# A change to a kernel

A Trainium2 kernel in raw Bass. Each change is traced through the code before it is run; then its result is given, and at the end why.

## The inputs

From the reference program:

~~~python
kernel_name = 'mk_recurrent_d2_jaxref_r8_dc5f8d'
~~~

The reference program's inputs, by name, type and shape:

~~~text
L0_attn_x: float32 [2, 1024, 128]
L0_attn_WQ: float32 [128, 128]
L0_attn_WK: float32 [128, 128]
L0_attn_WV: float32 [128, 128]
L0_attn_WO: float32 [128, 128]
L0_ffn_gate: float32 [128, 8]
L0_ffn_experts_w1: float32 [8, 128, 512]
L0_ffn_experts_w2: float32 [8, 512, 128]
L0_ffn_experts_w3: float32 [8, 128, 512]
L1_attn_W_omega: float32 [128, 128]
L1_attn_b_omega: float32 [128]
L1_attn_log_scale: float32 [128]
L1_attn_ln_gamma: float32 [512]
L1_attn_ln_beta: float32 [512]
L1_attn_W1: float32 [256, 512]
L1_attn_b1: float32 [256]
L1_attn_W2: float32 [128, 256]
L1_attn_b2: float32 [128]
L1_ffn_router_w: float32 [128, 8]
L1_ffn_w0_kernel: float32 [8, 128, 688]
L1_ffn_w1_kernel: float32 [8, 128, 688]
L1_ffn_wo_kernel: float32 [8, 688, 128]
~~~

## The kernel

This version passes the check below. Parts that the changes do not touch are left out, as marked.

~~~python
from contextlib import ExitStack
import numpy as np
import concourse.bass as bass
from concourse import mybir
ALU = mybir.AluOpType
ACT = mybir.ActivationFunctionType
F32 = mybir.dt.float32
BF16 = mybir.dt.bfloat16
I32 = mybir.dt.int32
I16 = mybir.dt.int16
AX_X = mybir.AxisListType.X
P = 128
B, S, D = 2, 1024, 128
T = B * S
NT = T // P
H, DK = 16, 8
HG = 4
NG = B * (H // HG)
QT = S // P
# ... lines 20 to 45 left out
def heads_of(j, n):
    if n > 256:
        return (j,)
    if n > 128:
        return (j, j + 1) if j % 2 == 0 else ()
    return tuple(range(HG)) if j == 0 else ()
STAGES = [(half, kt) for half in range(2) for kt in range(QT // 2 * half + QT // 2)]
NS = len(STAGES)
def exp_steps(stage):
    half, kt = STAGES[stage]
    heads = [heads_of(j, 512 - max(0, P * kt - 512 * half)) for j in range(HG)]
    return [("exp", stage, h) for h in heads if h]
def max_steps(g, i):
    steps = []
    for j in range(HG):
        for half in range(2 if i >= QT // 2 else 1):
            heads = heads_of(j, min(512, (i + 1) * P - 512 * half))
            if heads:
                steps.append(("p1", g, heads, i, half))
    return steps
def exp_units(stages):
    return sum(len(exp_steps(r)) for r in range(stages))
EXP_UNITS = exp_units(NS)
TALL = 96
CHOICE_STEPS = 13
# ... lines 71 to 85 stand in the diff
        return []
    if turn < CHOICE_STEPS:
        return [("choice",)]
# ... lines 89 to 131 stand in the diff
    out_t = out.rearrange("b (n p) d -> p (b n) d", p=P)
    qscr = nc.dram_tensor("q_parts", (P, 3, T), BF16, kind="Internal").ap()
    kscr = nc.dram_tensor("k_parts", (P, 3, 3, T), BF16, kind="Internal").ap()
    xs0 = nc.dram_tensor("slots0", (NB0 * P, ROW), F32, kind="Internal").ap()
    dest1 = nc.dram_tensor("dest1", (SLOTS1 + 2 * T, 1), I32, kind="Internal").ap()
    ys = [nc.dram_tensor("results0", (2 * T + NB0 * P, D), F32, kind="Internal").ap(),
          nc.dram_tensor("results1", (2 * T + SLOTS1, D), F32, kind="Internal").ap()]
    with ExitStack() as ctx:
        def sb(name, shape, dt=F32):
            return ctx.enter_context(nc.sbuf_tensor(name, shape, dt))
        def sem(name):
            return ctx.enter_context(nc.semaphore(name))
        C = sb("C", [P, C_W])
        ident = C[:, C_ID:C_ID + P]
        bc = sb("bc", [P, 4, P], BF16)
        ident_b, upper_b, before_b, ones_b = (bc[:, i, :] for i in range(4))
        ones_d = sb("ones_d", [P, P])
        ones_f = sb("ones_f", [P, P])
        idt = sb("idt", [P, 2 * NT], I32)
        rows = [sb("rows_a", [P, NT, ROW]), sb("rows_b", [P, NT, ROW])]
        xn = rows[0][:, :, 0:D]
        shared = sb("shared", [P, T])
        xnT = shared[:, :]
# ... lines 155 to 171 left out
        QK = region(0, 12288, BF16).rearrange("p (s j o t) -> p s j o t", s=3, j=HG, o=2)
        Pr = region(12288, 8192).rearrange("p (s j t) -> p s j t", s=4, j=HG)
# ... lines 174 to 177 left out
        spread_w = region(23808, HG * KR, BF16).rearrange("p (w j r) -> p w j r", w=2, j=HG)
        V = region(20480, NT * H * 9).rearrange("p (n h d) -> p n h d", n=NT, h=H)
        OT = region(22784, 1024)
        mrow = region(23808, 1024, BF16).rearrange("p (s t) -> p s t", s=2)
        MP = region(24832, 1024, BF16).rearrange("p (s m c) -> p s m c", s=2, m=32)
# ... lines 183 to 186 left out
        mpart = sb("mpart", [P, 32, 2])
        msm = sb("msm", [P, 4, 32])
        rc = sb("rc", [P, 4, HG])
# ... lines 190 to 214 left out
              [region(13824 + s * 2144 + 2 * H1, HT * D).rearrange("p (k d) -> p k d", k=HT)] for s in range(2)]
        hT1 = region(18112, 2 * HT * 512).rearrange("p (s k c) -> p s k c", s=2, k=HT)
        act1 = region(24256, 1024).rearrange("p (s c) -> p s c", s=2)
        assert 24256 + 1024 <= AW
        XT1 = region(6144, E * 512).rearrange("p (e g c) -> p e g c", e=E, g=G1)
        yb1 = region(0, 4 * 512).rearrange("p (s m d) -> p s m d", s=4, m=4)
        oh = region(18112, 8 * 512).rearrange("p (n c) -> p n c", n=8)
        iota = region(25280, 512)
        dest = region(25792, E * 4, I32)
        sums = shared[:, 0:1024].rearrange("p (a t) -> p a t", a=2)
        vecs = sb("vecs", [P, 16])
        ctxT = region(A2, 8192).rearrange("p (c t) -> p c t", c=4)
        tmpA = region(A2 + 8192, 2048)
        tmpB = region(A2 + 10240, 2048)
        cosT = region(A2 + 12288, 2048)
        sinT = region(A2 + 14336, 2048)
        h1g = region(A2 + 8192, 4096).rearrange("p (o t) -> p o t", o=2)
        banks = ctx.enter_context(nc.psum_tensor("banks", [P, 8, 512], F32))
        psE = banks[:, 0:4, :].rearrange("p (s a) c -> p s (a c)", s=2)
        psM = banks[:, 4:6, :]
        psO = banks[:, 6:8, :].rearrange("p a c -> p (a c)")
        ring_e = [banks[:, i, :] for i in range(3)]
        ring_m = [banks[:, 3 + i, :] for i in range(4)]
# ... lines 238 to 244 stand in the diff
            rb_sb h1_ps h1_pre h1_act h2_ps s1_done out_done dve_chain route_op gates_exp gates_d v_ones
# ... lines 246 to 251 stand in the diff
        xb_in = [sem(f"xb_in{i}") for i in range(XB0)]
        yb_out = [sem(f"yb_out{i}") for i in range(YB0)]
        ld_y = [sem(f"ld_y_{i}") for i in range(2)]
        ld_y1 = [sem(f"ld_y1_{i}") for i in range(2)]
        w_in = [sem(f"w_in{i}") for i in range(2)]
        wo_in = [sem(f"wo_in{i}") for i in range(2)]
        y1_out = [sem(f"y1_out{i}") for i in range(4)]
        block = ctx.enter_context(nc.Block())
        def chain(eng, name):
            count = [0]
            def link(ins):
                count[0] += 1
                ins.then_inc(Z[name], 1)
                eng.wait_ge(Z[name], count[0])
            return link
        def over_tiles(a):
            return a.unsqueeze(1).to_broadcast([P, NT, E])
        def over_experts(a):
            return a.unsqueeze(2).to_broadcast([P, NT, E])
        @block.sync
        def _(sp):
            for b in range(B):
                sp.dma_start(x_in[:, QT * b:QT * b + QT, :], x_t[:, QT * b:QT * b + QT, :]).then_inc(ld_x[b], 16)
# ... lines 275 to 280 left out
            sp.dma_start(region(23808, HG * KR, I16)[0:3 * HG * DK, :], spread_rows[0:3 * HG * DK, :]).then_inc(Z["ld_spread"], 16)
# ... lines 282 to 284 left out
            def store_parts(b):
                cols = slice(b * S, (b + 1) * S)
                sp.wait_ge(Z["rem_done"], 4 * (b + 1))
                sp.dma_start(qscr[:, :, cols], parts_q[:, :, cols]).then_inc(qk_store[b], 16)
                for a in range(3):
                    sp.dma_start(kscr[:, a, :, cols], parts_k[:, :, cols]).then_inc(qk_store[b], 16)
            def load_group(g):
                b, hq = divmod(g, H // HG)
                slot = g % 3
                if g < 3 or g == H // HG:
                    sp.wait_ge(qk_store[b], 64)
                if g >= 3:
                    sp.wait_ge(Z["e_ready"], EXP_UNITS * (g - 2))
                sp.dma_start(QK[0:KR, slot, :, 1, :],
                             bass.AP(kscr.tensor, HG * hq * KR * T + b * S,
                                     [[T, KR], [KR * T, HG], [1, S]])).then_inc(slot_in[slot], 16)
                for j in range(HG):
                    sp.dma_start(QK[0:KR, slot, j, 0, :],
                                 bass.AP(qscr.tensor, (HG * hq + j) * DK * 3 * T + b * S,
                                         [[T, 3 * DK], [0, 3], [1, S]])).then_inc(slot_in[slot], 16)
            def load_block(c, j):
                sp.dma_start(xb0[:, c, :], xs0[bass.ds(j * P, P), :]).then_inc(xb_in[c], 16)
            store_parts(0)
            load_group(1)
            store_parts(1)
            zero_rows = region(0, 12288, I16).rearrange("p (s m t) -> p s m t", s=3, t=S)
            for s in range(3):
# ... lines 312 to 322 stand in the diff
                    sp.dma_start(xs0, pad_rows).then_inc(Z["pads_in"], 16)
                elif g == 1:
                    sp.dma_start(w1_sb.rearrange("p (e i) -> p e i", e=E), w1.rearrange("e h i -> h e i")).then_inc(Z["ld_moe0"], 16)
                elif g == 2:
                    sp.dma_start(w3_sb.rearrange("p (e i) -> p e i", e=E), w3.rearrange("e h i -> h e i")).then_inc(Z["ld_moe0"], 16)
                elif g == 3:
                    sp.dma_start(w2_sb.rearrange("p (e k h) -> p e k h", e=E, k=4),
                                 w2.rearrange("e (k p) h -> p e k h", p=P)).then_inc(Z["ld_moe0"], 16)
                elif g == 4:
                    sp.dma_start(dest1[0:SLOTS1, :].rearrange("(p j) o -> p (j o)", p=P), ids[:, 2 * NT:4 * NT]).then_inc(Z["pads1_in"], 16)
                elif g == 5:
                    sp.dma_start(ys[1][0:2 * T, :], pad_rows[0:2 * T, 0:D]).then_inc(Z["pads1_in"], 16)
                elif g == 7:
                    sp.wait_ge(Z["scattered"], 16 * 2 * NT)
                    for c in range(XB0):
                        load_block(c, c)
            sp.wait_ge(Z["pv_done"], NG * NS)
            sp.dma_start(x1, x_t).then_inc(Z["ld_posr"], 16)
            sp.dma_start(pscale, bass.AP(pos_rows.tensor, 0, [[0, P], [1, S]])).then_inc(Z["ld_L1"], 16)
            sp.dma_start(rpos, bass.AP(pos_rows.tensor, S, [[0, P], [1, S]])).then_inc(Z["ld_L1"], 16)
            sp.dma_start(iota, bass.AP(pos_rows.tensor, 2 * S, [[0, P], [1, 512]])).then_inc(Z["ld_L1"], 16)
            sp.dma_start(WomT_sb, WomT).then_inc(Z["ld_L1"], 16)
            sp.dma_start(W1g, W1T.rearrange("(c p) o -> p c o", p=P)).then_inc(Z["ld_L1"], 16)
# ... lines 346 to 358 left out
            for c in range(2):
                tiles = slice(8 * c, 8 * c + 8)
                sp.dma_start(ya[:, tiles, :], ys[0][c * S:(c + 1) * S, :].rearrange("(n p) d -> p n d", p=P)).then_inc(ld_y[c], 16)
                sp.dma_start(yb[:, tiles, :], ys[0][T + c * S:T + (c + 1) * S, :].rearrange("(n p) d -> p n d", p=P)).then_inc(ld_y[c], 16)
            def load_expert(e):
# ... lines 364 to 366 left out
                for w, k in enumerate((w0k, w1k)):
# ... lines 368 to 381 left out
            for c in range(2):
                tiles = slice(8 * c, 8 * c + 8)
                sp.dma_start(ya[:, tiles, :], ys[1][c * S:(c + 1) * S, :].rearrange("(n p) d -> p n d", p=P)).then_inc(ld_y1[c], 16)
                sp.dma_start(yb[:, tiles, :], ys[1][T + c * S:T + (c + 1) * S, :].rearrange("(n p) d -> p n d", p=P)).then_inc(ld_y1[c], 16)
# ... lines 386 to 390 left out
        def _(pool):
            pool.memset(V, 1.0).then_inc(Z["v_ones"], 1)
            pool.memset(mpart[:, :, :], -BIG).then_inc(Z["mem_set"], 1)
            pool.memset(MP, 0.0).then_inc(Z["mem_set"], 1)
            def scatter_rows():
                for a in range(2):
                    for n in range(NT):
                        pool.wait_ge(Z["e_ready"], SCATTER_AT + 4 * (NT * a + n))
# ... lines 399 to 409 left out
            pool.wait_ge(Z["sel_ps"], 4 * HG)
            for s in range(3):
                if s:
                    pool.wait_ge(Z["tall_set"], 2 * s)
                pool.memset(QK[TALL:P, s, :, 1, :], 1.0).then_inc(Z["tall_set"], 1)
                pool.wait_ge(Z["tall_set"], 2 * s + 1)
                pool.memset(QK[TALL:P, s, :, 0, :], 0.0).then_inc(Z["tall_set"], 1)
# ... lines 417 to 438 left out
        def _(act):
# ... lines 440 to 442 left out
            for b in range(B):
                act.wait_ge(Z["sqrt0_in"], b + 1)
                act.activation(rstd[:, 1, QT * b:QT * b + QT], rstd[:, 0, QT * b:QT * b + QT], ACT.Sqrt).then_inc(Z["sqrt0_out"], 1)
            act.wait_ge(Z["v_ones"], 1)
            def spread_out(copy, u):
                w, half, j = u // 2 % 2, u % 2, u // 4
                act.wait_ge(Z["sel_ps"], u + 1)
                return copy(QK[0:KR, 0, j, w, 512 * half:512 * half + 512], banks[0:KR, SPREAD_BANK[u % 4], :])
            def across_copy(c):
                act.wait_ge(Z["xT_ps"], c + 1)
                act.copy(xnT[:, 512 * c:512 * c + 512], psM[:, 0, :]).then_inc(Z["xT_sb"], 1)
            across_copy(0)
            for c in range(4):
                cols = slice(512 * c, 512 * c + 512)
                for v in (2 * c, 2 * c + 1):
                    part = (parts_q, parts_k)[v % 2]
                    act.wait_ge(Z["proj_ps"], v + 1)
                    act.copy(part[:, 0, cols], psE[:, v % 2, 0:512]).then_inc(Z["p1_done"], 1)
                if c < 3:
                    across_copy(c + 1)
                for v in (2 * c, 2 * c + 1):
                    part = (parts_q, parts_k)[v % 2]
                    act.wait_ge(Z["r_done"], v + 1)
                    act.copy(part[:, 1, cols], rem[:, v % 2, :]).then_inc(Z["p2_done"], 1)
                act.wait_ge(Z["v_ps"], c + 1)
                act.copy(V[:, 4 * c:4 * c + 4, :, 0:DK],
                         psM[:, 1, :].rearrange("p (n h d) -> p n h d", n=4, h=H)).then_inc(Z["v_sb"], 1)
            for u in range(0, 4 * HG, 2):
                spread_out(act.copy, u).then_inc(Z["sel_a"], 1)
            act.wait_ge(Z["xn_ready"], 1)
            act.copy(rows[1][:, :, 0:D], xn).then_inc(Z["rows_ready"], 1)
            act.wait_ge(qk_store[0], 64)
# ... lines 475 to 481 stand in the diff
                        r, n = NS * k + stage, 512 - max(0, P * kt - 512 * half)
                        act.wait_ge(Z["e_ready"], e + 1)
                        if r >= 4:
                            act.wait_ge(Z["pv_done"], r - 3)
                        act.activation(Pr[:, r % 4, heads[0]:heads[-1] + 1, 0:n],
                                       ring_e[e % 3][:, 0:len(heads) * n].rearrange("p (j c) -> p j c", j=len(heads)), ACT.Exp,
                                       scale=SCALE).then_inc(Z["e_free"], 1)
                        e += 1
                    elif step[0] == "counts":
                        act.wait_ge(Z["gates_d"], 1)
                        act.activation(rs[:, 3, :], rs[:, 2, :], ACT.Exp).then_inc(Z["gates_exp"], 1)
                    elif step[0] == "evac":
                        _, g, half = step
                        act.wait_ge(Z["pv_done"], NS * g + (NS if half else QT // 2))
                        if g >= 1:
                            act.wait_ge(Z["turned"], 2 * (g - 1) + half + 1)
                        act.copy(OT[:, 512 * half:512 * half + 512], O).then_inc(Z["o_evac"], 1)
            def x_copy(c, j):
                act.wait_ge(Z["a_ps"], j + 1)
                if not isinstance(j, int) or j >= 2:
                    act.wait_ge(Z["u_ps"], j - 1)
                act.copy(xT0[:, c % 2, :], psO[:, 0:P]).then_inc(Z["a_sb"], 1)
# ... lines 504 to 598 left out
        def _(dve):
            link = chain(dve, "dve_chain")
            def layer_norm(src, times):
# ... lines 602 to 608 left out
                for n in range(NT):
                    ins = dve.tensor_scalar(xn[:, n, :], src[:, n, :], mv[:, n, 0:1], rstd[:, 2, n:n + 1],
                                            ALU.subtract, ALU.mult)
                ins.then_inc(Z["xn_ready"], 1)
            def root(var, times):
                dve.tensor_scalar(rstd[:, 0, :], var, EPS, None, ALU.add).then_inc(Z["sqrt_in"], 1)
                dve.wait_ge(Z["sqrt_out"], times)
                refine(slice(0, NT))
            def refine(tiles):
                var, sq, inv, t = (rstd[:, i, tiles] for i in range(4))
# ... lines 619 to 623 left out
            def first_max(values, best, onehot, t1, t2):
                link(dve.tensor_reduce(best, values, AX_X, ALU.max))
                link(dve.tensor_tensor(t1, values, over_experts(best), ALU.is_equal))
                link(dve.tensor_tensor(t1, t1, over_tiles(C[:, C_SEL:C_SEL + E]), ALU.mult))
                link(dve.tensor_reduce(t2, t1, AX_X, ALU.max))
                link(dve.tensor_tensor(onehot, t1, over_experts(t2), ALU.is_equal))
            def picked(dst, onehot, values, t):
                link(dve.tensor_tensor(t, onehot, values, ALU.mult))
                link(dve.tensor_reduce(dst, t, AX_X, ALU.add))
# ... lines 633 to 638 left out
            def moments(b):
                tiles = slice(QT * b, QT * b + QT)
                dve.wait_ge(ld_x[b], 16)
                for n in range(QT * b, QT * b + QT):
                    ins = dve.bn_stats(stat[:, n, :], x_in[:, n, :])
                link(ins)
                for n in range(QT * b, QT * b + QT):
                    ins = dve.bn_aggr(mv[:, n, :], stat[:, n, :])
                link(ins)
                dve.tensor_scalar(rstd[:, 0, tiles], mv[:, tiles, 1], EPS, None, ALU.add).then_inc(Z["sqrt0_in"], 1)
            def normalised(b):
                tiles = slice(QT * b, QT * b + QT)
                dve.wait_ge(Z["sqrt0_out"], b + 1)
                refine(tiles)
                for n in range(QT * b, QT * b + QT):
                    ins = dve.tensor_scalar(xn[:, n, :], x_in[:, n, :], mv[:, n, 0:1], rstd[:, 2, n:n + 1],
                                            ALU.subtract, ALU.mult)
# ... lines 656 to 668 left out
            for c in range(4):
                cols = slice(512 * c, 512 * c + 512)
                for v in (2 * c, 2 * c + 1):
                    part = (parts_q, parts_k)[v % 2]
# ... lines 673 to 676 left out
                    dve.tensor_tensor(rem[:, v % 2, :], psE[:, v % 2, 0:512], part[:, 0, cols],
                                      ALU.subtract).then_inc(Z["r_done"], 1)
                for v in (2 * c, 2 * c + 1):
                    part = (parts_q, parts_k)[v % 2]
                    dve.wait_ge(Z["p2_done"], v + 1)
                    dve.wait_ge(Z["r_done"], v + 1)
                    dve.tensor_tensor(part[:, 2, cols], rem[:, v % 2, :], part[:, 1, cols],
                                      ALU.subtract).then_inc(Z["rem_done"], 1)
                if c == 1:
                    dve.wait_ge(Z["rem_done"], 4)
                    for w, part in enumerate((parts_q, parts_k)):
                        for a in range(3):
                            ins = dve.tensor_copy(stacked[32 * a:32 * a + 32, w, :], part[0:32, a, 0:S])
                    ins.then_inc(Z["stacked_done"], 1)
            for u in range(1, 4 * HG, 2):
                w, half, j = u // 2 % 2, u % 2, u // 4
                dve.wait_ge(Z["sel_ps"], u + 1)
                dve.tensor_copy(QK[0:KR, 0, j, w, 512 * half:512 * half + 512], banks[0:KR, SPREAD_BANK[u % 4], :]).then_inc(Z["sel_d"], 1)
# ... lines 695 to 700 left out
            def first_max_steps(values, best, onehot, t1, t2):
                yield begin(dve.tensor_reduce(best, values, AX_X, ALU.max))
# ... lines 703 to 707 left out
                yield begin(dve.tensor_reduce(t2, t1, AX_X, ALU.max))
# ... lines 709 to 711 left out
            def picked_steps(dst, onehot, t):
                yield begin(dve.tensor_tensor(t, onehot, R[5], ALU.mult))
                after()
                yield begin(dve.tensor_reduce(dst, t, AX_X, ALU.add))
                after()
            def choice0():
# ... lines 718 to 722 left out
                yield dve.tensor_tensor(r_[2], r_[1], r_[0], ALU.subtract).then_inc(Z["gates_d"], 1)
            def positions0():
# ... lines 725 to 742 left out
                yield begin(dve.tensor_tensor(R[5], R[5], R[6], ALU.subtract))
# ... lines 744 to 748 left out
                yield begin(dve.tensor_reduce(blk_f[:, 0, 0:E], c8, AX_X, ALU.add))
                after()
                yield begin(dve.tensor_tensor_scan(blk_f[:, 1, 0:E], ones_f[:, 0:E], blk_f[:, 0, 0:E], 0.0, ALU.mult, ALU.add))
                after()
                yield begin(dve.tensor_tensor(blk_f[:, 2, 0:E], blk_f[:, 1, 0:E], blk_f[:, 0, 0:E], ALU.subtract))
                after()
                yield begin(dve.tensor_scalar(blk_f[:, 2, 0:E], blk_f[:, 2, 0:E], float(P), None, ALU.mult))
                after()
                yield begin(dve.tensor_tensor(R[5], R[5], over_tiles(blk_f[:, 2, 0:E]), ALU.add))
                after()
                yield from picked_steps(r_[6], R[2], R[8])
                yield from picked_steps(r_[7], R[3], R[8])
                dve.tensor_copy(posn[:, 0, :], r_[6])
                yield dve.tensor_copy(posn[:, 1, :], r_[7]).then_inc(Z["routed"], 1)
                c40 = cmp[:, :].rearrange("p (j e) -> p j e", e=E)
                yield begin(dve.tensor_tensor(c40, C[:, C_BLK:C_BLK + NB0].unsqueeze(2).to_broadcast([P, NB0, E]),
                                              blk_f[:, 1, 0:E].unsqueeze(1).to_broadcast([P, NB0, E]), ALU.is_ge))
                after()
                yield begin(dve.tensor_reduce(blk_f[:, 3, :], c40, AX_X, ALU.add))
                after()
                yield dve.tensor_scalar(blk_e[:, :], blk_f[:, 3, :], float(E - 1), None, ALU.min).then_inc(Z["blkpos_ready"], 1)
            choice, positions = choice0(), positions0()
            unit = 0
            dve.wait_ge(Z["mem_set"], 2)
            def unit_ready():
# ... lines 774 to 780 stand in the diff
                        ps = unit_ready()
                        part = mpart[:, :, :].rearrange("p (j i) h -> p j i h", j=HG)[:, heads[0]:heads[-1] + 1, i, half]
                        if len(heads) > 1:
                            ins = dve.tensor_reduce(part, ps[:, 0:len(heads) * n].rearrange("p (j c) -> p j c", j=len(heads)), AX_X, ALU.max)
                        elif i // 4 == half:
                            ins = dve.tensor_tensor_reduce(masked[:, unit % 4, 0:n], ps[:, 0:n], tail_mask[:, 512 - n:512], 1.0, -BIG,
                                                           ALU.add, ALU.max, part)
                        else:
                            ins = dve.tensor_reduce(part, ps[:, 0:n], AX_X, ALU.max)
                        ins.then_inc(Z["m_free"], 1)
                        unit += 1
                    elif step[0] == "logits":
                        dve.wait_ge(Z["lg_ps"], 1)
                        dve.tensor_copy(rt[:, 0, :, :], O[:, 0:NT * E].rearrange("p (n e) -> p n e", e=E)).then_inc(Z["lg_sb"], 1)
                        dve.wait_ge(Z["lg_sb"], 1)
                        dve.memset(O, 0.0).then_inc(Z["zero_o"], 1)
                    elif step[0] == "choice":
                        next(choice)
                    elif step[0] == "position":
                        next(positions)
                    elif step[0] == "counts":
                        ps = unit_ready()
                        dve.tensor_copy(R[5], ps[:, 0:128].rearrange("p (n e) -> p n e", e=E))
                        dve.tensor_copy(R[6], ps[:, 256:384].rearrange("p (n e) -> p n e", e=E)).then_inc(Z["pre_sb"], 1)
                        dve.wait_ge(Z["pre_sb"], 1)
# ... lines 806 to 824 stand in the diff
                        unit += 1
                    elif step[0] == "turn":
                        _, g, half = step
                        b, hq = divmod(g, H // HG)
                        ps = unit_ready().rearrange("p (n j c) -> p n j c", n=4, j=HG)
                        dve.wait_ge(Z["m_free"], unit)
                        link(dve.reciprocal(rc[:, :, :], ps[:, :, :, DK]))
                        n0 = QT * b + 4 * half
                        dve.tensor_tensor(attn[:, n0:n0 + 4, 32 * hq:32 * hq + 32].rearrange("p n (j d) -> p n j d", j=HG),
                                          ps[:, :, :, 0:DK], rc[:, :, :].unsqueeze(3).to_broadcast([P, 4, HG, DK]),
                                          ALU.mult).then_inc(Z["m_free"], 1)
                        unit += 1
            assert next(choice, None) is None and next(positions, None) is None
            def hidden(c, j):
                dve.wait_ge(Z["sg_done"], j + 1)
                dve.wait_ge(Z["u_ps"], j + 1)
                if not isinstance(j, int) or j >= 2:
                    dve.wait_ge(Z["y_ps"], j - 1)
                dve.tensor_tensor(hT0[:, c % 2, :], psE[:, c % 2, 512:1024], sg0[:, c % 2, :],
                                  ALU.mult).then_inc(Z["hid_done"], 1)
            def result(c, j, uses):
                dve.wait_ge(Z["y_ps"], j + 1)
                if not isinstance(uses, int) or uses:
# ... lines 848 to 859 left out
            dve.wait_ge(Z["pv_done"], NS * NG)
# ... lines 861 to 879 left out
            def combine(sem_, value, c):
                tiles = slice(8 * c, 8 * c + 8)
                dve.wait_ge(sem_, value)
                dve.tensor_tensor(ya[:, tiles, :], ya[:, tiles, :], yb[:, tiles, :], ALU.add).then_inc(Z["f_done"], 1)
            def finish(layer, c):
                tiles = slice(4 * c, 4 * c + 4)
                dve.wait_ge(Z["gated"], 2 * layer + c // 2 + 1)
                link(dve.tensor_tensor(ya[:, tiles, :], ya[:, tiles, :], s_sb[:, tiles, :], ALU.mult))
                return dve.tensor_tensor(x1[:, tiles, :], x1[:, tiles, :], ya[:, tiles, :], ALU.add)
# ... lines 889 to 909 left out
            link(dve.tensor_reduce(r_[0], R[0], AX_X, ALU.max))
            dve.tensor_tensor(R[1], R[0], over_experts(r_[0]), ALU.subtract).then_inc(Z["gates_d"], 1)
            dve.wait_ge(Z["gates_exp"], 2)
            link(dve.tensor_reduce(r_[0], R[1], AX_X, ALU.add))
# ... lines 914 to 917 left out
            link(dve.tensor_tensor(R[1], R[0], R[4], ALU.subtract))
# ... lines 919 to 929 left out
            def pair(a):
                return a.rearrange("p (g i) e -> p g i e", i=2)
            for a in range(2):
                link(dve.tensor_tensor(pair(pre[a])[:, :, 1, :], pair(pre[a])[:, :, 1, :], pair(tot[a])[:, :, 0, :], ALU.add))
            link(dve.tensor_tensor(pair(R[9])[:, :, 0, :], pair(tot[0])[:, :, 0, :], pair(tot[0])[:, :, 1, :], ALU.add))
            link(dve.tensor_scalar(pair(R[9])[:, :, 0, :], pair(R[9])[:, :, 0, :], float(C1), None, ALU.min))
            slots = C[:, C_SLOT:C_SLOT + NT * E].rearrange("p (n e) -> p n e", e=E)
            for a in range(2):
                if a == 1:
                    for i in range(2):
                        link(dve.tensor_tensor(pair(pre[1])[:, :, i, :], pair(pre[1])[:, :, i, :], pair(R[9])[:, :, 0, :], ALU.add))
# ... lines 941 to 959 left out
            for a in range(2):
                link(dve.tensor_tensor(r_[4], r_[6 + a], r_[2 + a], ALU.subtract))
# ... lines 962 to 964 left out
                link(dve.tensor_tensor(r_[2 + a], r_[2 + a], tileS[a], ALU.subtract))
# ... lines 966 to 968 left out
            def summed_half(c, t, b):
                cols = slice(S * b, S * b + S)
# ... lines 971 to 974 left out
            def phase_half(b):
                cols = slice(S * b, S * b + S)
# ... lines 977 to 980 left out
            def first_layer_centred():
                dve.wait_ge(Z["wg_ps"], 1)
                for c in range(4):
                    ins = dve.tensor_tensor(W1g[:, c, :], W1g[:, c, :], psO[:, 512:768], ALU.subtract)
                ins.then_inc(Z["wg_done"], 1)
            def recurrence(e, k):
# ... lines 987 to 990 left out
                elif (e, k) == (0, 5):
                    link(dve.tensor_scalar(tmpA, tmpB, 1.0 / TWO_PI, ROUND, ALU.mult, ALU.add))
                    link(dve.tensor_scalar(tmpA, tmpA, ROUND, None, ALU.subtract))
# ... lines 994 to 1027 left out
                elif (e, k) == (5, 5):
                    dve.tensor_tensor(ctxT[:, 3, :], ctxT[:, 3, :], tmpA, ALU.subtract).then_inc(Z["ctx_ready"], 1)
                elif (e, k) == (6, 1):
                    link(dve.tensor_tensor(s_sb, xn, b2_sb.unsqueeze(1).to_broadcast([P, NT, D]), ALU.add))
            def context_norm():
# ... lines 1033 to 1038 left out
                link(dve.tensor_tensor(r_[3], r_[1], r_[2], ALU.subtract))
# ... lines 1040 to 1063 left out
            def scaled(u):
                c, o = divmod(u, 2)
                cols = slice(512 * c, 512 * c + 512)
# ... lines 1067 to 1069 left out
            def attended(c):
                dve.wait_ge(Z["h2_ps"], c + 1)
                tiles = slice(4 * c, 4 * c + 4)
                dve.tensor_tensor(s_sb[:, tiles, :], psM[:, c % 2, :].rearrange("p (n d) -> p n d", d=D),
                                  s_sb[:, tiles, :], ALU.add).then_inc(Z["s1_done"], 1)
                dve.wait_ge(Z["s1_done"], c + 1)
            def weighted(c):
                tiles = slice(8 * c, 8 * c + 8)
                dve.wait_ge(ld_y1[c], 32)
                for a, y in enumerate((ya, yb)):
                    ins = dve.tensor_tensor(y[:, tiles, :], y[:, tiles, :],
                                            rows[a][:, tiles, W_META:ID_META].to_broadcast([P, 8, D]), ALU.mult)
# ... lines 1082 to 1096 left out
        def _(pe):
# ... lines 1098 to 1109 left out
            for c in range(4):
                cols = slice(512 * c, 512 * c + 512)
# ... lines 1112 to 1124 left out
            def logits(ps):
# ... lines 1126 to 1134 left out
            pe.wait_ge(Z["stacked_done"], 1)
            for u in range(4 * HG):
                w, half, j = u // 2 % 2, u % 2, u // 4
                if 2 <= u < 4:
                    pe.wait_ge(Z["r_done"], 5 + u)
                elif u >= 4:
                    pe.wait_ge(Z["sel_d" if u % 2 else "sel_a"], u // 2 - 1)
                pe.matmul(banks[0:KR, SPREAD_BANK[u % 4], :], spread_w[0:3 * HG * DK, w, j, :],
                          stacked[0:3 * HG * DK, w, 512 * half:512 * half + 512], start=True, stop=True).then_inc(Z["sel_ps"], 1)
            pe.wait_ge(Z["v_sb"], 4)
            pe.wait_ge(Z["rem_done"], 8)
            pe.wait_ge(Z["bc_done"], 1)
            pe.wait_ge(Z["mem_set"], 2)
            pe.wait_ge(Z["sel_a"], 2 * HG)
            pe.wait_ge(Z["sel_d"], 2 * HG)
            unit = 0
            e = 0
            loaded = -1
            def unit_free():
                if unit >= 4:
                    pe.wait_ge(Z["m_free"], unit - 3)
                return ring_m[unit % 4]
            for k in range(-1, NG + 1):
# ... lines 1158 to 1172 stand in the diff
                            ins = pe.matmul(ring_e[e % 3][:, at * n:at * n + n], QK[:, slot, j, 1, P * kt:P * kt + P],
                                            QK[:, slot, j, 0, q:q + n], start=True, stop=kt // 4 != half)
                            if kt // 4 == half:
                                ins = pe.matmul(ring_e[e % 3][:, at * n:at * n + P], upper_b, ident_b, start=False, stop=True)
                        ins.then_inc(Z["e_ready"], 1)
                        e += 1
                    elif step[0] == "p1":
                        _, g, heads, i, half = step
                        slot = g % 3
                        if g > loaded:
                            if g > 0:
                                pe.wait_ge(slot_in[slot], 16 * (HG + 1) * (g // 3 + (slot > 0)))
                            loaded = g
                        n = min(512, (i + 1) * P - 512 * half)
                        ps = unit_free()
                        for at, j in enumerate(heads):
                            ins = pe.matmul(ps[:, at * n:at * n + n], QK[0:rows_p1, slot, j, 0, P * i:P * i + P],
                                            QK[0:rows_p1, slot, j, 1, 512 * half:512 * half + n], start=True, stop=len(heads) == 1)
                            if len(heads) > 1:
                                ins = pe.matmul(ps[:, at * n + n - P:at * n + n], ident_b, upper_b, start=False, stop=True)
                        ins.then_inc(Z["m_ready"], 1)
                        unit += 1
                    elif step[0] == "logits":
                        pe.wait_ge(Z["ld_gate"], 32)
                        logits(O)
                    elif step[0] == "counts":
                        ps = unit_free()
                        counts(0, 128, ps)
                        pe.wait_ge(Z["pre_ps"], 1)
                        pe.sem_inc(Z["m_ready"], 1)
# ... lines 1203 to 1209 stand in the diff
                                ins = pe.matmul(ps[32 * j:32 * j + 32, P * i:P * i + P],
                                                MP[:, g % 2, j * QT + 4 * half + i, :], ident_b, start=True, stop=True)
                        ins.then_inc(Z["m_ready"], 1)
                        unit += 1
                    elif step[0] == "pv":
                        _, g, stage = step
                        half, kt = STAGES[stage]
                        b, hq = divmod(g, H // HG)
                        q, r = max(P * kt - 512 * half, 0), NS * g + stage
                        pe.wait_ge(Z["e_free"], EXP_UNITS * g + exp_units(stage + 1))
                        if kt == 0 and r > 0:
                            pe.wait_ge(Z["o_evac"], 2 * g + half)
                        elif kt == 0:
                            pe.wait_ge(Z["zero_o"], 1)
                        for j in range(HG):
                            ins = pe.matmul(O[32 * j:32 * j + DK + 1, q:512], V[:, QT * b + kt, HG * hq + j, :],
                                            Pr[:, r % 4, j, 0:512 - q], start=(kt == 0), stop=(kt == 4 * half + 3))
                        ins.then_inc(Z["pv_done"], 1)
                    elif step[0] == "turn":
                        _, g, half = step
                        pe.wait_ge(Z["o_evac"], 2 * g + half + 1)
                        ps = unit_free()
                        for n in range(4):
                            q = P * (4 * half + n)
                            ins = pe.transpose(ps[:, P * n:P * n + P], OT[:, q:q + P], ident)
                        ins.then_inc(Z["turned"], 1)
                        pe.wait_ge(Z["turned"], 2 * g + half + 1)
                        pe.sem_inc(Z["m_ready"], 1)
                        unit += 1
            pe.wait_ge(Z["m_free"], unit)
# ... lines 1240 to 1247 left out
            def up(c, j, last=False):
                pe.wait_ge(Z["a_sb"], j + 1)
                for w, (gathered, drained, done) in enumerate((("w1_now", "sg_done", "g_ps"), ("w3_now", "hid_done", "u_ps"))):
# ... lines 1251 to 1426 left out
def shape_constants():
# ... lines 1428 to 1446 left out
    spread = np.zeros((3, HG, DK, 2, HG, DK, 3, 3), np.int16)
    for j in range(HG):
# ... lines 1449 to 1452 left out
    spread = np.concatenate([spread.reshape(3 * HG * DK, 2 * HG * KR), np.zeros((2, 2 * HG * KR), np.int16)])
# ... lines 1454 to 1478 left out
~~~

## The check

Each version is built for the chip and then run in the instruction-level simulator with its race detector on. The run must end, and the outputs must be finite and agree with the reference within bounds. A version can fail by a data race, a semaphore race, a deadlock, NaN or inf, wrong values, a read of memory that it has not written, or a refusal by the build. The simulator fills memory that was never written with NaN and refuses most reads of bytes that still belong to an earlier tile.

## Change 1, to the kernel above

~~~diff
--- before.py
+++ after.py
@@ -71,15 +71,24 @@
 POSITION_STEPS = 22
 SPREAD_BANK = (1, 3, 0, 2)
 SCATTER_AT = 4 * EXP_UNITS + 4
-FIRST_TILES, LATER_TILES = (7, 4, 5, 2), (0, 6, 3, 1)
-FIRST_PAIRS = 23
-def opening_plan():
-    plan = []
-    for i in (7, 0, 6, 1, 5, 2, 4, 3):
-        plan += max_steps(0, i)
-        if i == 1:
-            plan.append(("logits",))
-    return plan + [("negmax", 0), ("maxrow", 0, 0), ("maxrow", 0, 1)]
+MAX_TILES = ((3, 0, 2, 1), (7, 4, 6, 5))
+OPENING, LEAD, ROW_DELAY = 22, 40, 3
+def maxima_stream():
+    steps, due = [], []
+    def count(step):
+        steps.append(step)
+        for d in due:
+            d[0] -= 1
+        while due and due[0][0] <= 0:
+            steps.append(due.pop(0)[1])
+    for g in range(NG):
+        for half in range(2):
+            for i in MAX_TILES[half]:
+                for step in max_steps(g, i):
+                    count(step)
+            steps.append(("negmax", g, half))
+            due.append([ROW_DELAY, ("maxrow", g, half)])
+    return steps + [d[1] for d in due]
 def routing_step(k, pair):
     turn = 12 * (k - 1) + pair // 3
     if k < 1 or pair % 3 != 1 or pair // 3 >= 12:
@@ -89,43 +98,48 @@
     if turn == CHOICE_STEPS + 1:
         return [("counts",)]
     return [("position",)] if CHOICE_STEPS + 2 <= turn < CHOICE_STEPS + 2 + POSITION_STEPS else []
-def step_plan(k):
-    if k < 0:
-        return opening_plan()
-    tiles = FIRST_TILES if k else FIRST_TILES + LATER_TILES
-    first = [s for i in tiles for s in max_steps(k + 1, i)] if k + 1 < NG else []
-    later = [s for i in LATER_TILES for s in max_steps(k + 2, i)] if k + 2 < NG else []
-    plan = []
-    pair = 0
-    for r in range(NS):
-        exps = exp_steps(r) if k < NG else []
-        for n, step in enumerate(exps):
-            plan.append(step)
-            if pair < FIRST_PAIRS:
-                plan += first[len(first) * pair // FIRST_PAIRS:len(first) * (pair + 1) // FIRST_PAIRS]
-            else:
-                plan += later[pair - FIRST_PAIRS:pair - FIRST_PAIRS + 1]
-            plan += routing_step(k, pair)
-            pair += 1
-            if k + 1 < NG and pair == FIRST_PAIRS:
-                plan.append(("negmax", k + 1))
-            if k + 1 < NG and pair == FIRST_PAIRS + 1:
-                plan += [("maxrow", k + 1, 0), ("maxrow", k + 1, 1)]
-            if n == (len(exps) - 1) // 2:
+def all_plans():
+    stream = maxima_stream()
+    place = [0, 0]
+    def maxima(upto):
+        part = []
+        while place[0] < len(stream) and (place[1] < upto or stream[place[0]][0] != "p1"):
+            step = stream[place[0]]
+            place[0] += 1
+            place[1] += step[0] == "p1"
+            part.append(step)
+        return part
+    plans = {-1: maxima(14) + [("logits",)] + maxima(OPENING)}
+    half0 = exp_units(QT // 2)
+    n = 0
+    for k in range(NG + 1):
+        plan = []
+        pair = 0
+        for r in range(NS):
+            exps = exp_steps(r) if k < NG else []
+            for i, step in enumerate(exps):
+                plan.append(step)
+                n += 1
+                plan += maxima(OPENING + (LEAD + half0 - OPENING) * n // half0 if n < half0 else n + LEAD)
+                plan += routing_step(k, pair)
+                pair += 1
+                if i == (len(exps) - 1) // 2:
+                    plan += value_steps(k, r)
+            if not exps:
                 plan += value_steps(k, r)
-        if not exps:
-            plan += value_steps(k, r)
-        if r == 2 and k > 0:
-            plan.append(("turn", k - 1, 1))
-        if r == 6 and k < NG:
-            plan.append(("turn", k, 0))
-    return plan
+            if r == 2 and k > 0:
+                plan.append(("turn", k - 1, 1))
+            if r == 6 and k < NG:
+                plan.append(("turn", k, 0))
+        plans[k] = plan
+    return plans
 def value_steps(k, r):
     if r < 2:
         return [("pv", k - 1, NS - 2 + r)] + ([("evac", k - 1, 1)] if r == 1 else []) if k > 0 else []
     if k == NG:
         return []
     return [("pv", k, r - 2)] + ([("evac", k, 0)] if r - 2 == QT // 2 - 1 else [])
+PLANS = all_plans()
 def build(nc, x, WQ, WK, WV, WO, gate, w1, w2, w3, WomT, b_om, log_scale, gamma, beta, W1T, b1, W2T, b2,
           router, w0k, w1k, wok, consts, pos_rows, ids, pad_rows, spread_rows, out):
     x_t = x.rearrange("b (n p) d -> p (b n) d", p=P)
@@ -238,7 +252,7 @@
         O = banks[:, 7, :]
         names = """sum_ps sum_sb ld_const bc_done zeros_in tall_set half_ready sqrt0_in sqrt0_out ld_spread stacked_done sel_ps sel_a sel_d ld_proj ld_moe0 ld_posr ld_L1 pads_in pads1_in xn_ready xT_ps xT_sb proj_ps
             p1_done rem_done v_ps v_sb ld_gate lg_ps lg_sb selb_ready pre_ps pre_sb routed
-            m_ready m_free e_ready e_free pv_done o_evac turned mp_ready mrow_ready mrow_in
+            m_ready m_free e_ready e_free pv_done o_evac turned mp_ready mrow_ready
             aT_ps aT_sb s_ps s_done rows_ready scattered blkpos_ready a_ps a_sb g_ps u_ps
             sg_done hid_done w1_now w3_now y_ps y_done f_done gated ew_free om_ps om_done
             phi_ready abs_ready trig_done ctx_ready sq_done st_ps wprep cb_ps rb_diag rb_ps
@@ -246,6 +260,7 @@
             r_done p2_done mem_set zero_o x2_done wg_ps wg_done el_done sqrt_in sqrt_out
             y1_done disp_ps disp_sb oh_ready dest_in sin_done u1_ps g1_ps hid1_done act1_done gate_zero lt_ps lt_sb"""
         Z = {n: sem(n) for n in names.split()}
+        mrow_in = [sem(f"mrow_in{i}") for i in range(2)]
         ld_x = [sem(f"ld_x{i}") for i in range(2)]
         qk_store = [sem(f"qk_store{i}") for i in range(B)]
         slot_in = [sem(f"slot_in{i}") for i in range(3)]
@@ -312,11 +327,12 @@
                 sp.dma_start(zero_rows[KR:TALL, s, :, :],
                              bass.AP(spread_rows.tensor, 3 * HG * DK * 2 * HG * KR, [[0, TALL - KR], [0, 2 * HG], [1, S]])).then_inc(Z["zeros_in"], 16)
             for g in range(NG):
-                sp.wait_ge(Z["mrow_ready"], 2 * (g + 1))
-                if g == 0:
-                    sp.wait_ge(Z["tall_set"], 6)
-                for j in range(HG):
-                    sp.dma_start(QK[TALL:TALL + 3, g % 3, j, 0, :], mrow[32 * j:32 * j + 3, g % 2, :]).then_inc(Z["mrow_in"], 16)
+                sp.wait_ge(Z["tall_set"], 2 * min(g + 1, 3))
+                for half in range(2):
+                    sp.wait_ge(Z["mrow_ready"], 2 * g + half + 1)
+                    for j in range(HG):
+                        sp.dma_start(QK[TALL:TALL + 3, g % 3, j, 0, 512 * half:512 * half + 512],
+                                     mrow[32 * j:32 * j + 3, g % 2, 512 * half:512 * half + 512]).then_inc(mrow_in[half], 16)
                 if 2 <= g + 2 < NG:
                     load_group(g + 2)
                 if g == 0:
@@ -475,7 +491,7 @@
             act.wait_ge(qk_store[1], 64)
             e = 0
             for k in range(NG + 1):
-                for step in step_plan(k):
+                for step in PLANS[k]:
                     if step[0] == "exp":
                         _, stage, heads = step
                         half, kt = STAGES[stage]
@@ -774,7 +790,7 @@
                 dve.wait_ge(Z["m_ready"], unit + 1)
                 return ring_m[unit % 4]
             for k in range(-1, NG + 1):
-                for step in step_plan(k):
+                for step in PLANS[k]:
                     if step[0] == "p1":
                         _, g, heads, i, half = step
                         n = min(512, (i + 1) * P - 512 * half)
@@ -806,19 +822,21 @@
                         dve.sem_inc(Z["m_free"], 1)
                         unit += 1
                     elif step[0] == "negmax":
-                        g = step[1]
-                        mp = MP[:, g % 2, :, :]
+                        _, g, half = step
+                        tiles = slice(4 * half, 4 * half + 4)
+                        mp = MP[:, g % 2, :, :].rearrange("p (j i) c -> p j i c", j=HG)[:, :, tiles, :]
+                        top, low = (msm[:, i, :].rearrange("p (j i) -> p j i", j=HG)[:, :, tiles] for i in range(2))
                         dve.wait_ge(Z["m_free"], unit)
-                        link(dve.tensor_reduce(msm[:, 0, :], mpart[:, :, :], AX_X, ALU.max))
-                        link(dve.tensor_scalar(mp[:, :, 0], msm[:, 0, :], -1.0, None, ALU.mult))
-                        link(dve.scalar_tensor_tensor(msm[:, 1, :], msm[:, 0, :], -1.0, mp[:, :, 0], ALU.mult, ALU.subtract))
-                        link(dve.tensor_copy(mp[:, :, 1], msm[:, 1, :]))
-                        dve.tensor_tensor(mp[:, :, 2], msm[:, 1, :], mp[:, :, 1], ALU.subtract).then_inc(Z["mp_ready"], 1)
+                        link(dve.tensor_reduce(top, mpart[:, :, :].rearrange("p (j i) h -> p j i h", j=HG)[:, :, tiles, :], AX_X, ALU.max))
+                        link(dve.tensor_scalar(mp[:, :, :, 0], top, -1.0, None, ALU.mult))
+                        link(dve.scalar_tensor_tensor(low, top, -1.0, mp[:, :, :, 0], ALU.mult, ALU.subtract))
+                        link(dve.tensor_copy(mp[:, :, :, 1], low))
+                        dve.tensor_tensor(mp[:, :, :, 2], low, mp[:, :, :, 1], ALU.subtract).then_inc(Z["mp_ready"], 1)
                     elif step[0] == "maxrow":
                         _, g, half = step
                         ps = unit_ready()
                         if g >= 2:
-                            dve.wait_ge(Z["mrow_in"], 64 * (g - 1))
+                            dve.wait_ge(mrow_in[half], 64 * (g - 1))
                         dve.tensor_copy(mrow[:, g % 2, 512 * half:512 * half + 512], ps).then_inc(Z["mrow_ready"], 1)
                         dve.wait_ge(Z["mrow_ready"], 2 * g + half + 1)
                         dve.sem_inc(Z["m_free"], 1)
@@ -1158,15 +1176,16 @@
                 rows_p1 = KR if k < 0 else TALL
                 if k == 0:
                     pe.wait_ge(Z["zeros_in"], 48)
-                    pe.wait_ge(Z["tall_set"], 6)
-                if 0 <= k < NG:
-                    pe.wait_ge(Z["mrow_in"], 64 * (k + 1))
-                for step in step_plan(k):
+                if 0 <= k < 3:
+                    pe.wait_ge(Z["tall_set"], 2 * k + 2)
+                for step in PLANS[k]:
                     if step[0] == "exp":
                         _, stage, heads = step
                         half, kt = STAGES[stage]
                         q, slot = max(P * kt, 512 * half), k % 3
                         n = 512 * half + 512 - q
+                        if kt == 0 and heads[0] == 0:
+                            pe.wait_ge(mrow_in[half], 64 * (k + 1))
                         if e >= 3:
                             pe.wait_ge(Z["e_free"], e - 2)
                         for at, j in enumerate(heads):
@@ -1203,7 +1222,7 @@
                         unit += 1
                     elif step[0] == "maxrow":
                         _, g, half = step
-                        pe.wait_ge(Z["mp_ready"], g + 1)
+                        pe.wait_ge(Z["mp_ready"], 2 * g + half + 1)
                         ps = unit_free()
                         for i in range(4):
                             for j in range(HG):
~~~

### Trace

1. The diff in order.
 - Plan functions: `opening_plan` and `step_plan` become `maxima_stream`, `all_plans` and `PLANS`; negmax now carries a half, and maxrow follows it after `ROW_DELAY` p1 steps.
 - Names: `mrow_in` leaves `Z` and becomes two semaphores, one per half.
 - SP loop: `tall_set` is awaited per group; the mrow DMAs go to QK rows 96..98 as 512-column halves.
 - ACT and DVE: they iterate `PLANS[k]`.
 - DVE negmax works on 4 tiles of `mpart`, `msm` and `MP`; maxrow waits on `mrow_in[half]`.
 - PE: `tall_set` waits at k=0,1,2, `mrow_in[half]` at the first exp of a half, `mp_ready` at `2 * g + half + 1`.

2. Counts. `exp_steps`: widths 512, 384, 256, 128 give 4, 4, 2, 1 units. Half 0 is 11; half 1 is 16+11=27; `EXP_UNITS`=38. `max_steps`: i=0..3 give 1, 2, 4, 4 = 11; i=4..7 give 5, 6, 8, 8 = 27; again 38. `MAX_TILES[0]` and `[1]` cover exactly those tiles.

3. Stream positions, in p1 counts. negmax(g,0) follows p1 38g+11, maxrow(g,0) follows 38g+14, negmax(g,1) follows 38g+38, maxrow(g,1) follows 38g+41. For g=7 the last maxrow is appended at the end. `maxima(upto)` also takes the non-p1 steps that come next. Opening: 14 p1 with negmax(0,0) and maxrow(0,0), logits, then up to 22. During n=1..10 the target is 22+29n//11: 24, 27, 29, 32, 35, 37, 40, 43, 45, 48; n=11 gives 51. maxrow(0,1) therefore sits at n=8, before half 1's first exp at n=12. For g from 1 to 6, maxrow(g,1) is at n=38g+1 and maxrow(g,0) at n=38g-26 (g=1: p1 52, n=12). All 304 p1 steps are out by n=264, so nothing is lost. `PLANS` is evaluated after `value_steps` is defined.

4. Do the engines agree on `unit`? PE and DVE both count p1, counts, maxrow and turn from the same list, so the `ring_m` slots match. `.then_inc(Z["mp_ready"], 1)` happens twice per group, and PE asks for 2g+half+1: 1, 2, ..., 16. That agrees.

5. Can PE hang on the mrow rows? At n=38g+1 PE needs `mrow_in[0]` >= 64(g+1). SP issues those DMAs after `mrow_ready` 2g+1, reached at n=38g-26. Before that SP must leave iteration g-1: `mrow_ready` 2g at n=38g-37, and `load_group(g+1)` with `e_ready` >= 38(g-1), both earlier. Half 1: PE waits at n=38g+12, maxrow(g,1) is at 38g+1. Last group: maxrow(7,1) at n=264, wait at 278; SP blocks on `scattered` only after issuing these DMAs. No cycle.

6. Can PE hang on a slot? p1 of group g+2 first appears when n+40 >= 38(g+2)+1, so n=38g+37. `load_group(g+2)` is issued after `mrow_ready` 2g+2 (n=38g+1; n=8 for g=0) and `e_ready` 38g. Both precede it. The slot wait for g=3 is 80, one load of 5 DMAs; for g=4 it is 160, two loads. These agree.

7. Does a mrow DMA overwrite rows still read? The target slot g%3 was read by exps of group g-3. SP in iteration g-2 waited in `load_group(g)` on `e_ready` >= 38(g-2), which covers group g-3. p1 reads rows 0..95 only. Half 0 exps read columns 0..511 while half 1's DMA writes 512..1023, so those are disjoint.

8. Is the memset of rows 96..127 ordered? Pool increments `tall_set` twice per slot in turn, each next memset waiting for the previous one. SP waits 2 min(g+1,3): 2, 4, 6. PE waits 2, 4, 6 at k=0, 1, 2. Slot s is finished at 2s+2. The p1 steps of later groups inside plan 0 need rows 72..95, held by `zeros_in` 48 for all three slots. Dropping the wait for 6 therefore exposes nothing.

9. Could the shared semaphore be met by a later group's DMAs? The Trainium skill's DMA page warns that two DMAs in flight on one semaphore can fill each other's count. Half 0: group g+1's DMAs follow maxrow(g+1,0), at n=38g+12, whose PE matmuls follow PE's wait for 64(g+1) at n=38g+1. Half 1: DMAs of g+1 follow n=38g+39 (g=6: n=264), after the wait at 38g+12 (240). So group g has landed in full before g+1 starts on that semaphore. The four DMAs within one group are awaited only at their total of 64. With one semaphore for both halves this would not hold; the split closes it.

10. `mrow` reuse: maxrow(g,half) waits `mrow_in[half]` >= 64(g-1), exactly groups 0..g-2, the last readers of that parity and half. DVE writing half 1 while a DMA reads half 0 touches other columns. `mrow` aliases `spread_w`, but its last PE read precedes the maxrow matmuls on PE, and DVE waits for those.

11. `MP`: maxrow(g,half) reads index `j * QT + 4 * half + i`, the tiles negmax(g,half) wrote. negmax(g+2,half) follows DVE's `unit_ready` for maxrow(g,half). Columns 3..31 stay zero from the Pool memset. `mpart` for tiles 0..3 at h=1 stays -BIG from its memset, and `mem_set` 2 is awaited. negmax first waits `m_free` >= unit, so every p1 result has landed; p1 of the next group writes after the linked reduce.

12. Shapes: reduce input is [P,4,4,2] to `top` [P,4,4]; `mp[:, :, :, 0]` is [P,4,4] with strides 256 and 32 elements; `low` is [P,4,4]. All are SBUF operands starting at partition 0, with at most three free dims. Each dependent step is under `link`, and the last read of `low` is ordered by `mp_ready`.

13. SP's weight loads for g=0..5 hang on `mrow_ready` values that now arrive later in the plan, never earlier; at g=7 `scattered` decides as before. Logits uses bank 7 only, and its `zero_o` still precedes the first pv. Routing steps depend on k and pair, unchanged; 37 turns end at k=4, pair 1, exp 154, below `SCATTER_AT`=156. Net one more semaphore; space is unchanged.

14. Weighing: no fault appears. The riskiest new access is the half-wise DMA into QK rows 96..98 read by the exp matmuls; it is closed by `pe.wait_ge(mrow_in[half], 64 * (k + 1))` together with the plan order of step 9. What remains is the hidden lines, for instance another user of the removed name. The forecast is that the version passes.

Verdict before the run: it passes the check (chance of passing: 88 in 100).

### Result

The version passed the check. It also gave the right result on a Trainium2 chip.

## Why change 1 passed

A near version failed with a semaphore race:

~~~text
SemaphoreRace: PE (I-7024) waits for semaphore $144 mrow_in >= 960, which can be met by SP (I-205) (incremented it to 912), SP (I-206) (incremented it to 928), SP (I-207) (incremented it to 944), SP (I-208) (incremented it to 960) and also by SP (I-206) (incremented it to 928), SP (I-207) (incremented it to 944), SP (I-208) (incremented it to 960), SP (I-210) (incremented it to 976): on hardware the wait may pass after either.
~~~

From that version to this one:

~~~diff
--- before.py
+++ after.py
@@ -253,5 +253,5 @@
         names = """sum_ps sum_sb ld_const bc_done zeros_in tall_set half_ready sqrt0_in sqrt0_out ld_spread stacked_done sel_ps sel_a sel_d ld_proj ld_moe0 ld_posr ld_L1 pads_in pads1_in xn_ready xT_ps xT_sb proj_ps
             p1_done rem_done v_ps v_sb ld_gate lg_ps lg_sb selb_ready pre_ps pre_sb routed
-            m_ready m_free e_ready e_free pv_done o_evac turned mp_ready mrow_ready mrow_in
+            m_ready m_free e_ready e_free pv_done o_evac turned mp_ready mrow_ready
             aT_ps aT_sb s_ps s_done rows_ready scattered blkpos_ready a_ps a_sb g_ps u_ps
             sg_done hid_done w1_now w3_now y_ps y_done f_done gated ew_free om_ps om_done
@@ -261,4 +261,5 @@
             y1_done disp_ps disp_sb oh_ready dest_in sin_done u1_ps g1_ps hid1_done act1_done gate_zero lt_ps lt_sb"""
         Z = {n: sem(n) for n in names.split()}
+        mrow_in = [sem(f"mrow_in{i}") for i in range(2)]
         ld_x = [sem(f"ld_x{i}") for i in range(2)]
         qk_store = [sem(f"qk_store{i}") for i in range(B)]
@@ -332,5 +333,5 @@
                     for j in range(HG):
                         sp.dma_start(QK[TALL:TALL + 3, g % 3, j, 0, 512 * half:512 * half + 512],
-                                     mrow[32 * j:32 * j + 3, g % 2, 512 * half:512 * half + 512]).then_inc(Z["mrow_in"], 16)
+                                     mrow[32 * j:32 * j + 3, g % 2, 512 * half:512 * half + 512]).then_inc(mrow_in[half], 16)
                 if 2 <= g + 2 < NG:
                     load_group(g + 2)
@@ -836,5 +837,5 @@
                         ps = unit_ready()
                         if g >= 2:
-                            dve.wait_ge(Z["mrow_in"], 64 * (2 * g + half - 3))
+                            dve.wait_ge(mrow_in[half], 64 * (g - 1))
                         dve.tensor_copy(mrow[:, g % 2, 512 * half:512 * half + 512], ps).then_inc(Z["mrow_ready"], 1)
                         dve.wait_ge(Z["mrow_ready"], 2 * g + half + 1)
@@ -1185,5 +1186,5 @@
                         n = 512 * half + 512 - q
                         if kt == 0 and heads[0] == 0:
-                            pe.wait_ge(Z["mrow_in"], 64 * (2 * k + half + 1))
+                            pe.wait_ge(mrow_in[half], 64 * (k + 1))
                         if e >= 3:
                             pe.wait_ge(Z["e_free"], e - 2)
~~~

The change most easily breaks at group 7. For groups 0 to 6, `maxrow(g, 1)` sits behind the first exp of group g. PE has then already met its half 0 wait before the half 1 DMAs can start. The stream runs out of p1 steps at exp 264, and `return steps + [d[1] for d in due]` puts `maxrow(7, 1)` there, ahead of group 7's first exp at 267. The DMAs of both halves can then be in flight when PE waits for half 0.

`.then_inc(mrow_in[half], 16)` with `pe.wait_ge(mrow_in[half], 64 * (k + 1))` keeps this right. At k = 7 only half 0's DMAs can bring that count to 512.

The near version counted both halves on one semaphore. Its wait `64 * (2 * k + half + 1)` gives 960 for k = 7, half 0, the value in the message. SP I-205 to I-208 are likely group 7's four half 0 DMAs, and I-210 the first of half 1. The message says that three of the former plus I-210 may also reach 960, so PE could read a row not yet landed. The rule comes from the message. The Trainium skill's DMA page states the same: two DMAs in flight on one semaphore can fill each other's count.

The trace in hindsight. The forecast was right. Step 9 decided it: it orders each half's DMAs of group g+1 behind PE's wait for group g, and says one semaphore for both halves would not hold. Step 3 supplies the position that matters, `maxrow(7, 1)` at exp 264. Step 9 did not name group 7 half 0 as the place where sharing fails, though its numbers give it. A recount of 11, 27 and 38 units, of 240, 264, 267 and 278, and of 154 below 156 agrees. One detail in step 5 is off: its "`mrow_ready` 2g at n=38g-37" does not hold for g=1, where step 3 puts `maxrow(0, 1)` at n=8, not n=1. That is still before n=12, so the step's conclusion stands. The pass settles, for the simulator and for the one chip run reported, the doubt in step 14 about another user of the removed name.

To carry over. When a group of DMAs is split into halves that are awaited separately, check at the first, middle and last group whether the later half can be issued before the earlier half's wait has passed. If it can, and the later half is not ordered after the earlier half's increments either, a shared semaphore's count does not tell which DMAs landed.
